# A change to a kernel

A Trainium2 kernel in raw Bass. Each change is traced through the code before it is run; then its result is given, and at the end why.

## The inputs

The reference program's inputs, by name, type and shape:

~~~text
x: float32 [32, 128, 128]
ctx_1024: float32 [32, 128, 128]
L0_xattn_Wq: float32 [128, 128]
L0_xattn_bq: float32 [128]
L0_xattn_Wk: float32 [128, 128]
L0_xattn_bk: float32 [128]
L0_xattn_Wv: float32 [128, 128]
L0_xattn_bv: float32 [128]
L0_xattn_Wo: float32 [128, 128]
L0_xattn_bo: float32 [128]
L0_ffn_conf_w: float32 [8, 128]
L0_ffn_conf_b: float32 [8]
L0_ffn_gate_w: float32 [8, 512, 128]
L0_ffn_up_w: float32 [8, 512, 128]
L0_ffn_down_w: float32 [8, 128, 512]
L0_ffn_wealth: float32 [8]
~~~

## The kernel

This version passes the check below. Parts that the changes do not touch are left out, as marked.

~~~python
import math
from contextlib import ExitStack
import concourse.bass as bass
from concourse import mybir
ALU = mybir.AluOpType
ACT = mybir.ActivationFunctionType
AX_X = mybir.AxisListType.X
F32 = mybir.dt.float32
F16 = mybir.dt.float16
BF16 = mybir.dt.bfloat16
U32 = mybir.dt.uint32
I32 = mybir.dt.int32
# ... lines 13 to 18 left out
def attention_moe_kernel(nc, x_tok, ctx_t, qk_pack, vo_pack, bias_pack, w_pack, out_tok):
    L, NB, D = x_tok.shape
    E, _, I3 = w_pack.shape
    I = I3 // 3
    H, HD = 16, D // 16
    UB = 4
    UNITS = NB // UB
# ... lines 26 to 33 left out
    TOP = 2
# ... lines 35 to 38 left out
    ROW = D + 2
    BLOCKS = (NT * TOP + E * (P - 1)) // P
# ... lines 41 to 44 left out
    FULL = (FULL_UNITS * UT * TOP - E * (TT - 1)) // TT
# ... lines 46 to 56 left out
    assert L == P and D == P and E == UNITS and HD == 8 and L == 2 * CH
    with ExitStack() as ctx:
# ... lines 59 to 116 left out
        x2hat_both = sb("x2hat", [P, 2, UB, P])
        x2hat = [x2hat_both[:, i] for i in range(2)]
# ... lines 119 to 125 left out
        hot = sb("hot", [P, TOP, UB, E])
        chosen = sb("chosen", [P, UB, E], BF16)
        chosen_sum = sb("chosen_sum", [P, E])
        before = sb("before", [P, E], BF16)
# ... lines 130 to 134 left out
        place = sb("place", [P, TOP, UB, E])
        rows_to = [sb(f"rows_to{i}", [P, TOP, UB], U32) for i in range(2)]
        pair_id = sb("pair_id", [P, UB, TOP], U32)
        unit_ids = sb("unit_ids", [P, UB, TOP], U32)
        unit_start = sb("unit_start", [P, UB, TOP], U32)
        token_rows = [sb(f"token_rows{i}", [P, UB, TOP, ROW]) for i in range(2)]
        row_halves = [rows[:].rearrange("p b s r -> p (b s r)").bitcast(F16).rearrange("p (b s r) -> p b s r", b=UB, s=TOP) for rows in token_rows]
        row_ids = [rows[:].rearrange("p b s r -> p (b s r)").bitcast(U32).rearrange("p (b s r) -> p b s r", b=UB, s=TOP) for rows in token_rows]
# ... lines 143 to 217 left out
        BACK = UB * TOP * P
        def back_of(flat):
            return flat.rearrange("p (b s d) -> p b s d", b=UB, s=TOP)
# ... lines 221 to 227 left out
        by_token = nc.dram_tensor("by_token", (NT * TOP, D), F32, kind="Internal").ap()
# ... lines 229 to 282 left out
        row_hi_done = sem("row_hi_done")
        row_lo_done = sem("row_lo_done")
        row_id_done = sem("row_id_done")
        id_next = sem("id_next")
# ... lines 287 to 344 left out
        def units(body, last_body):
            for u in range(UNITS - 1):
                body(u, u % 2)
            last_body(UNITS - 1, (UNITS - 1) % 2)
        DVE_OUTS = [2, 3, 4, 5, 6]
        HALVES = [slice(UNITS * UB - UB, UNITS * UB - UB // 2), slice(UNITS * UB - UB // 2, UNITS * UB)]
        def tiles(engine, step, ahead=0):
# ... lines 352 to 379 left out
        def tail_bank(u):
            return bank[4] if last(u) else bank[7]
        def first(u):
            return isinstance(u, int) and u == 0
        def last(u):
            return isinstance(u, int) and u == UNITS - 1
        @block.sync
        def _(sp):
# ... lines 388 to 437 left out
            def load_tile(i, k):
                if i == 0:
                    sp.wait_ge(full_table, FULL_TABLE)
                    for rows in dispatched:
                        sp.wait_ge(rows, 16 * UB * TOP * FULL_UNITS // 2)
                if i == FULL - 3:
                    pad()
                if i == FULL:
                    sp.wait_ge(padded, 16 * (E + 1))
                    sp.wait_ge(table, ROWS_AT)
                    for rows in dispatched:
                        sp.wait_ge(rows, 16 * NB * TOP // 2)
# ... lines 450 to 454 left out
                sp.dma_start_transpose(xgT[:, k, :, 0:size(i) * P], by_expert_halves[bass.ds(at, size(i) * P), 0:2 * D]).then_inc(xgT_loaded[k], 16)
                sp.dma_start(row_meta[:, i % METAS, 0:size(i)], by_expert[bass.ds(at, size(i) * P), D:D + 2].rearrange("(s p) r -> p s r", s=size(i))).then_inc(meta_loaded[i % METAS], 16)
# ... lines 457 to 463 left out
            def load_last(j):
                i = LAST + j
                at = row_of(i)
                sp.dma_start_transpose(last_xgT[j][:, :, 0:size(i) * P], by_expert_halves[bass.ds(at, size(i) * P), 0:2 * D]).then_inc(last_loaded[j], 16)
                sp.dma_start(last_meta[:, j, 0:size(i)], by_expert[bass.ds(at, size(i) * P), D:D + 2].rearrange("(s p) r -> p s r", s=size(i))).then_inc(last_loaded[j], 16)
# ... lines 469 to 474 left out
            back = by_token.rearrange("(u b t s) d -> u t b s d", u=UNITS, b=UB, s=TOP)
# ... lines 476 to 498 left out
        def _(pool):
            n_made = [0]
            def made(ins):
                ins.then_inc(const_made, 1)
                n_made[0] += 1
                pool.wait_ge(const_made, n_made[0])
            def rstd(mv_done, mv, ve, nm, ve_done, rs, rs_done, shift, shift_done, u):
                pool.wait_ge(mv_done, UB * (u + 1))
                pool.tensor_tensor(nm[:], zero[:], mv[:, :, 0], ALU.subtract).then_inc(ve_done, 1)
                pool.tensor_tensor(ve[:], mv[:, :, 1], eps[:], ALU.add).then_inc(ve_done, 1)
                pool.wait_ge(ve_done, 2 * u + 2)
                pool.tensor_tensor(rs[:], ve[:], minus_half[:], ALU.pow).then_inc(rs_done, 1)
                pool.wait_ge(rs_done, u + 1)
                pool.tensor_tensor(shift[:], nm[:], rs[:], ALU.mult).then_inc(shift_done, 1)
            def front(u):
                if u >= 1:
                    pool.wait_ge(xhat_done, UB * u)
                rstd(mv1_done, mv1, ve1, nm1, ve1_done, rstd1, rstd1_done, shift1, shift1_done, u)
            def tail(u):
                rstd(mv2_done, mv2, ve2, nm2, ve2_done, rstd2, rstd2_done, shift2, shift2_done, u)
            def tail_rows(u, par):
# ... lines 520 to 530 stand in the diff
                        scatter(u, b, s)
            def scatter(u, b, s):
# ... lines 533 to 555 stand in the diff
                    scatter(u - 2, 0, 1)
                    pool.wait_ge(x2T_copied, u)
                    scatter(u - 2, 1, 0)
                    pool.wait_ge(qk_done, 2 * (u + 2))
                    scatter(u - 2, 1, 1)
                    pool.wait_ge(lg_tanh, u)
# ... lines 562 to 573 stand in the diff
            made(pool.memset(eps[:], EPS))
            made(pool.memset(seed_bias[:], SEED_BIAS))
            made(pool.memset(half_one[:], 0.5))
            made(pool.memset(half_scale[:], 0.5 / WSCALE))
            made(pool.memset(zero[:], 0.0))
            made(pool.memset(forbid[:], 0.0))
            for half in range(2):
                rows = slice(half * CH, half * CH + CH)
                made(pool.affine_select(forbid[rows, :], forbid[rows, :], [[1, CH]], ALU.is_ge, LOWEST, base=0, channel_multiplier=-1))
            ones_h = ones[:, 0:H].rearrange("p (r j) -> p r j", r=RG)
            made(pool.affine_select(headsel[:], ones_h, [[-4 * HD, RG], [-HD, 4]], ALU.is_ge, 0.0, base=0, channel_multiplier=1))
            made(pool.affine_select(headsel[:], headsel[:], [[4 * HD, RG], [HD, 4]], ALU.is_ge, 0.0, base=HD - 1, channel_multiplier=-1))
            front(0)
            made(pool.iota(iota8[:], [[1, E]], base=0, channel_multiplier=0, allow_small_or_imprecise_dtypes=True))
            made(pool.memset(ones_b[:], 1.0))
            made(pool.memset(zero_b[:], 0.0))
            made(pool.tensor_copy(ident_b[:], ident[:]))
            made(pool.affine_select(earlier[:], ones_b[:], [[1, P]], ALU.is_gt, 0.0, base=0, channel_multiplier=-1))
            made(pool.iota(region[:], [[REGION, E]], base=0, channel_multiplier=0, allow_small_or_imprecise_dtypes=True))
            made(pool.iota(pair_id[:], [[TOP * L, UB], [1, TOP]], base=0, channel_multiplier=TOP))
            made(pool.iota(full_no[:], [[TB, FULL]], base=0, channel_multiplier=0, allow_small_or_imprecise_dtypes=True))
# ... lines 595 to 605 left out
            made(pool.memset(unit_ids[:], TOP * UT))
            made(pool.memset(unit_start[:], 0))
            made(pool.memset(pad_row[:], 0.0))
            made(pool.memset(pad_row[:, D + 1:D + 2], FAR))
            made(pool.tensor_copy(pad_row[:, D + 1:D + 2].bitcast(U32), pad_row[:, D + 1:D + 2]))
# ... lines 611 to 613 left out
                        least = stored_by(cut, k)
                        pool.memset(least_counts[:, g, k:k + 1], float(least)).then_inc(early_made, 1)
                        pool.memset(more_counts[:, g, k:k + 1], float(stored_by(TILES, k) - least)).then_inc(early_made, 1)
            def biases():
                n = [0]
                def part(ins):
                    ins.then_inc(bias_made, 1)
                    n[0] += 1
                    pool.wait_ge(bias_made, n[0])
                pool.wait_ge(bias_loaded, 16)
                lifted = bias_given[:, 0:QK].rearrange("p (m d) -> p m d", m=2)
                part(pool.tensor_tensor(lifted, lifted, ones[:].unsqueeze(1).to_broadcast([P, 2, P]), ALU.add))
                part(pool.memset(bias_rows[:], 0.0))
                part(pool.tensor_copy(bias_part[0], bias_given))
                part(pool.tensor_copy(bias_rows[0:1, :], bias_part[0][0:1, :]))
                part(pool.tensor_tensor(bias_rest, bias_given, bias_part[0], ALU.subtract))
                part(pool.tensor_copy(bias_part[1], bias_rest))
                part(pool.tensor_copy(bias_rows[32:33, :], bias_part[1][32:33, :]))
                part(pool.tensor_tensor(bias_rest, bias_rest, bias_part[1], ALU.subtract))
                part(pool.tensor_copy(bias_part[0], bias_rest))
# ... lines 634 to 644 stand in the diff
            def tile_step(i, k):
                pool.wait_ge(y_done, blocks(i + 1))
                for s in range(size(i)):
                    number = row_number[:, i % METAS, s, 1:2] if i < LAST else last_number[:, i - LAST, s, 1:2]
                    pool.indirect_dma_start(by_token, bass.IndirectOffsetOnAxis(ap=number, axis=0),
                                            y_sb[:, k, s, :], None, bounds_check=NT * TOP - 1,
                                            oob_is_err=False).then_inc(y_stored[k], 16)
                if i == 2:
                    tail_rows(UNITS - 1, (UNITS - 1) % 2)
                if 5 <= i < 5 + UB:
                    dispatch(UNITS - 1, [i - 5])
            tiles(pool, tile_step)
        @block.scalar
        def _(act):
            def weights(u, par, m):
                act.wait_ge(w_loaded[par][m], 16 * (u // 2) + 16)
                act.activation(w_both[:, u, 0, m * I:(m + 1) * I], w_raw[par][:, m, :], ACT.Copy, scale=WSCALE).then_inc(whi_done, 1)
            def norm(dst, u, rs, shift, done):
                for b in range(UB):
                    act.activation(dst[:, b, :], x_all[:, bass.ds(u * UB + b, 1), :].rearrange("p o d -> p (o d)"),
                                   ACT.Identity, bias=shift[:, b:b + 1], scale=rs[:, b:b + 1]).then_inc(done, 1)
            def front_norm(u):
                act.wait_ge(shift1_done, u + 1)
                if not first(u):
                    act.wait_ge(xT_ps, u)
                norm(xhat, u, rstd1, shift1, xhat_done)
            def tail_norm(u, par):
                act.wait_ge(shift2_done, u + 1)
                if u >= 2:
                    act.wait_ge(row_lo_done, TOP * (u - 1))
                norm(x2hat[par], u, rstd2, shift2, x2hat_done)
            def front_copy_x(u):
                act.wait_ge(xT_ps, u + 1)
                act.activation(xT[:], bank[0][:], ACT.Copy).then_inc(xT_copied, 1)
# ... lines 679 to 692 left out
            def front_keys(u, par, js):
# ... lines 694 to 696 left out
                for j in js:
                    act.activation(Kexp[par][:, :, j, :], kT[:].rearrange("p (c s) -> p c s", s=CH), ACT.Copy,
                                   scale=headmask[:, j:j + 1]).then_inc(kexp_done, 1)
            def z_seed(u):
                act.wait_ge(z_done, UB * (u + 1))
                if first(u):
# ... lines 703 to 711 left out
            def off_scores(u, b):
                act.wait_ge(scores_ps, UB * u + b + 1)
                if b >= 2 or not first(u):
                    act.wait_ge(av_done, UB * u + b - 1)
                act.activation(Pm_banks[b % 2][:, 2:RG, :], scores4[:, 2:RG, 0:2 * SPAN], ACT.Relu).then_inc(off_done, 1)
            def tail_x2(u, par):
                act.wait_ge(x2T_ps, u + 1)
                act.activation(x2T[:], tail_bank(u), ACT.Copy).then_inc(x2T_copied, 1)
            def tail_rows(u, par):
                act.wait_ge(x2hat_done, UB * (u + 1))
                if u >= 2:
                    act.wait_ge(dispatched[par], 16 * UB * TOP * (u // 2))
                act.activation(row_halves[par][:, :, :, 0:D], x2hat[par][:].unsqueeze(2).to_broadcast([P, UB, TOP, D]), ACT.Copy).then_inc(row_hi_done, 1)
# ... lines 725 to 727 left out
            def tail_tanh2(u):
                act.wait_ge(vdiff_done, u + 1)
                if not first(u):
                    act.wait_ge(weights_done, TOP * u)
                act.activation(vtanh[:], vdiff[:], ACT.Tanh, scale=0.5).then_inc(vtanh_done, 1)
            def tail_weights(u, par):
                act.wait_ge(vtanh_done, u + 1)
                for s, sign in enumerate((-1.0, 1.0)):
                    act.activation(token_rows[par][:, :, s, D], vtanh[:], ACT.Identity, bias=half_scale[:],
                                   scale=sign * 0.5 / WSCALE).then_inc(weights_done, 1)
            def body(u, par):
                if first(u):
                    off_scores(u, 0)
                for m in range(3):
                    weights(u, par, m)
                if not first(u):
                    off_scores(u, 0)
                if u + 1 < PLAIN:
                    front_neg(u + 1, 0)
                front_exp(u + 1, 0)
                front_norm(u + 1)
                off_scores(u, 1)
                front_keys(u + 1, 1 - par, range(2))
                front_copy_x(u + 1)
                if not first(u):
                    tail_norm(u - 1, 1 - par)
                off_scores(u, 2)
                if u + 1 < PLAIN:
                    front_neg(u + 1, 1)
                if not first(u):
                    tail_x2(u - 1, 1 - par)
                front_exp(u + 1, 1)
                z_seed(u)
                if not first(u):
                    tail_tanh1(u - 1)
                front_keys(u + 1, 1 - par, range(2, 4))
                off_scores(u, 3)
                z_series(u)
                if not first(u):
# ... lines 767 to 774 stand in the diff
                z_seed(u)
# ... lines 776 to 785 stand in the diff
            act.activation(exp_warm[:], ones[:, 0:1], ACT.Exp)
            front_norm(0)
            act.wait_ge(const_dve, 5)
            front_neg(0, 0)
            front_copy_x(0)
            front_exp(0, 0)
            front_neg(0, 1)
            front_exp(0, 1)
            front_keys(0, 0, range(1))
            units(body, last_body)
            def results(i, kk):
                act.wait_ge(y_ps, i + 1)
                if i < LAST:
                    act.wait_ge(meta_loaded[i % METAS], 16 * (i // METAS) + 16)
                else:
                    act.wait_ge(last_loaded[i - LAST], 32)
                if at_least(i, 4):
                    act.wait_ge(y_stored[kk], stored_before(i))
                for s in range(size(i)):
                    act.activation(y_sb[:, kk, s, :], bank[6 + kk % 2][:, s * P:(s + 1) * P], ACT.Copy,
# ... lines 806 to 813 left out
            def high(i, k, q):
# ... lines 815 to 818 left out
                act.activation(hid_hi[:, k % 2, slot, :], hid[:, slot, :], ACT.Copy).then_inc(hi_done, 1)
            def tile_step(i, k):
# ... lines 821 to 835 left out
                if i == 3:
                    tail_rows(UNITS - 1, (UNITS - 1) % 2)
# ... lines 838 to 844 left out
            def copy_out(u):
                act.wait_ge(sum_ps, u + 1)
                act.activation(x_all[:, u * UB:(u + 1) * UB, :].rearrange("p b d -> p (b d)"), bank[u], ACT.Copy).then_inc(act_out_done, 1)
# ... lines 848 to 861 left out
        def _(dve):
# ... lines 863 to 906 left out
            def front_z(u, par):
                if not first(u):
                    dve.wait_ge(o_done, u)
                for b in range(UB):
                    cols = slice(b * L, (b + 1) * L)
                    dve.tensor_tensor_scan(Z[:, cols], ones[:], qT[par][:, cols], 0.0, ALU.mult, ALU.subtract).then_inc(z_done, 1)
# ... lines 913 to 921 left out
            def mask_scores(u, b):
                dve.wait_ge(scores_ps, UB * u + b + 1)
                if b >= 2 or not first(u):
                    dve.wait_ge(av_done, UB * u + b - 1)
                dve.tensor_scalar(Pm_banks[b % 2][:, 0:2, :], scores4[:, 0:2, 0:2 * SPAN], 0.0, None, ALU.max).then_inc(diag_done, 1)
            def tail_o(u, par):
                dve.wait_ge(av_done, UB * (u + 1))
                dve.wait_ge(rz_done, u + 1)
                dve.tensor_tensor(oT[:], bank[6][:], Z[:], ALU.mult).then_inc(o_done, 1)
# ... lines 931 to 934 left out
            def tail_bids(u):
                dve.wait_ge(lg_tanh, u + 1)
                if first(u):
# ... lines 938 to 945 left out
                dve.tensor_tensor(vdiff[:], top[:, :, 1], top[:, :, 0], ALU.subtract).then_inc(vdiff_done, 1)
            def tail_choose(u):
# ... lines 948 to 952 left out
                        dve.wait_ge(router, step[0])
                for b in range(UB):
                    done(dve.max_index(topi[:, b, :], top[:, b, :], bids[:, b, :]), wait=(b == UB - 1))
                for s in range(TOP):
                    done(dve.tensor_tensor(hot[:, s], iota8[:].unsqueeze(1).to_broadcast([P, UB, E]),
                                           topi[:, :, s:s + 1].to_broadcast([P, UB, E]), ALU.is_equal), wait=(s == 1))
                done(dve.tensor_tensor(chosen[:], hot[:, 0], hot[:, 1], ALU.add))
            def tail_place(u):
                dve.wait_ge(rank_ps, u + 1)
                for g, (_, under) in enumerate(GROUPS):
                    if u == under:
                        dve.tensor_tensor(early_to[:, g, :], tail_bank(u)[0:1, 96:96 + E], region[0:1, :], ALU.add).then_inc(early_counts, 1)
                dve.tensor_tensor(rank[:], tail_bank(u)[:, 64:64 + UB * E].rearrange("p (b e) -> p b e", b=UB),
                                  region[:].unsqueeze(1).to_broadcast([P, UB, E]), ALU.add).then_inc(placing, 1)
                dve.tensor_reduce(chosen_sum[:], chosen[:].rearrange("p b e -> p e b"), AX_X, ALU.add).then_inc(placing, 1)
                dve.wait_ge(placing, 3 * u + 2)
                dve.tensor_tensor(place[:], hot[:], rank[:].unsqueeze(1).to_broadcast([P, TOP, UB, E]), ALU.mult).then_inc(placing, 1)
                dve.tensor_tensor(before[:], before[:], chosen_sum[:], ALU.add).then_inc(before_done, 1)
                dve.wait_ge(placing, 3 * u + 3)
                if u >= 2:
# ... lines 973 to 978 stand in the diff
                dve.scalar_tensor_tensor(w_both[:, u, 1, cols], w_raw[par][:, m, :], WSCALE, w_both[:, u, 0, cols], ALU.mult, ALU.subtract).then_inc(wlo_done, 1)
            n_full = [0]
            def full_entry(ins):
                ins.then_inc(full_table, 1)
                n_full[0] += 1
                dve.wait_ge(full_table, n_full[0])
            row_bits = P.bit_length() - 1
            def full_segments():
                dve.wait_ge(full_ps, 1)
                full_entry(dve.tensor_copy(full_u[:], bank[0][0:1, 0:E]))
                full_entry(dve.tensor_scalar(full_u[:], full_u[:], row_bits + 1, 1, ALU.logical_shift_right, ALU.logical_shift_left))
                full_entry(dve.tensor_copy(full[:], full_u[:]))
                full_entry(dve.tensor_tensor_scan(full_to[:], ones[0:1, 0:E], full[:], 0.0, ALU.mult, ALU.add))
                full_entry(dve.scalar_tensor_tensor(full_step[:], full[:], float(-P), region[0:1, 1:2].to_broadcast([1, E]), ALU.mult, ALU.add))
            def full_tiles():
                each_full = [1, FULL, E]
                full_entry(dve.tensor_tensor(full_passed[:], full_no[:].unsqueeze(2).to_broadcast(each_full), full_to[:].unsqueeze(1).to_broadcast(each_full), ALU.is_ge))
                full_entry(dve.tensor_tensor(full_rows, full_passed[:], full_step[:].unsqueeze(1).to_broadcast(each_full), ALU.mult))
                full_entry(dve.tensor_reduce(full_row[:], full_rows, AX_X, ALU.add))
                full_entry(dve.scalar_tensor_tensor(row_at[:, 0:FULL], full_no[:], float(P), full_row[:], ALU.mult, ALU.add))
# ... lines 999 to 1008 left out
            def table_taken():
                entry(dve.tensor_scalar(taken_to[:, 1:1 + E], full_to[:], float(TB * FULL), None, ALU.min))
                entry(dve.tensor_tensor(taken[:], taken_to[:, 1:1 + E], taken_to[:, 0:E], ALU.subtract))
                entry(dve.scalar_tensor_tensor(seg_base[:, 0:E], taken[:], float(P), seg_base[:, 0:E], ALU.mult, ALU.add))
            def table_segments():
# ... lines 1014 to 1019 left out
                entry(dve.tensor_tensor(seg[:, 0:E], seg[:, 0:E], taken[:], ALU.subtract))
            def table_steps():
                entry(dve.tensor_tensor_scan(seg_to[:], ones[0:1, 0:SEGS], seg[:], 0.0, ALU.mult, ALU.add))
                entry(dve.scalar_tensor_tensor(seg_base[:, E:SEGS], seg[:, 0:E], float(P), seg_base[:, 0:E], ALU.mult, ALU.add))
                entry(dve.tensor_tensor(seg_step[:], seg_base[:, 1:SEGS + 1], seg_base[:, 0:SEGS], ALU.subtract))
# ... lines 1025 to 1063 left out
            def body(u, par):
                if first(u):
                    mask_scores(u, 0)
                    front_v(0, 0)
                else:
                    tail_o(u - 1, 1 - par)
                front_v(u + 1, 1 - par)
                if not first(u):
                    mask_scores(u, 0)
                    tail_x1(u - 1)
                    tail_stats(u - 1)
                    tail_aggregate(u - 1)
                elu_k(u + 1, 1 - par)
                mask_scores(u, 1)
                front_z(u, par)
                for m in range(3):
                    weights(u, par, m)
                mask_scores(u, 2)
                if u + 2 < UNITS:
                    dve.wait_ge(shift1_done, u + 2)
                    front_stats(u + 2, par)
                    front_aggregate(u + 2)
                elu_q(u + 1, 1 - par)
                front_zerr(u)
                if not first(u):
                    tail_bids(u - 1)
                    tail_choose(u - 1)
                mask_scores(u, 3)
                front_rz(u)
                if not first(u):
                    tail_place(u - 1)
            def last_body(u, par):
                tail_o(u - 1, 1 - par)
                mask_scores(u, 0)
                tail_x1(u - 1)
                tail_stats(u - 1)
                tail_aggregate(u - 1)
                mask_scores(u, 1)
                front_z(u, par)
                full_segments()
                mask_scores(u, 2)
                front_zerr(u)
                mask_scores(u, 3)
# ... lines 1107 to 1116 stand in the diff
                    dve.tensor_scalar(Kexp[0][:, :, j, :], kT[:].rearrange("p (c s) -> p c s", s=CH), headmask[:, j:j + 1], None,
                                      ALU.mult).then_inc(kexp_done, 1)
            dve.memset(Vexp[0][:], 0.0)
            front_stats(0, 0)
            front_aggregate(0)
            dve.wait_ge(qk_loaded, 16)
            for b_c, b_n, b_1 in ((bk_c, bk_neg, bk_one), (bq_c, bq_neg, bq_one)):
                dve.tensor_scalar(b_n[:], b_c, -1.0, None, ALU.mult).then_inc(const_dve, 1)
                dve.tensor_scalar(b_1[:], b_c, 1.0, None, ALU.add).then_inc(const_dve, 1)
            dve.wait_ge(const_made, N_EARLY)
            dve.tensor_reduce(headmask[:], headsel[:].rearrange("p r j -> p j r"), AX_X, ALU.add).then_inc(const_dve, 1)
            dve.memset(Vexp[1][:], 0.0)
            dve.wait_ge(const_dve, 5)
            elu_k(0, 0)
            first_keys(range(1, 4))
            elu_q(0, 0)
            dve.wait_ge(shift1_done, 1)
            front_stats(1, 1)
            front_aggregate(1)
            dve.wait_ge(const_loaded, 16)
# ... lines 1137 to 1143 stand in the diff
                dve.wait_ge(up_ps, step + 1)
                if at_least(i, 1):
                    dve.wait_ge(lo_done, step - 1)
                dve.scalar_tensor_tensor(hid[:, slot, :], bank[2 + slot], 1.0 / WSCALE, silu[:, slot, :],
                                         ALU.mult, ALU.mult).then_inc(hid_done, 1)
            def low(i, k, q):
                slot = half_slot(i, q)
                dve.wait_ge(hi_done, blocks(i) + q + 1)
                dve.tensor_tensor(hid_lo[:, k % 2, slot, :], hid[:, slot, :], hid_hi[:, k % 2, slot, :], ALU.subtract).then_inc(lo_done, 1)
            def tile_step(i, k):
                hidden(i, k, 0)
# ... lines 1155 to 1160 stand in the diff
                    if i == 4 and q == 0:
                        tail_bids(UNITS - 1)
                if i == 0:
                    tail_stats(UNITS - 1)
                    tail_aggregate(UNITS - 1)
                if i == 1:
                    table_taken()
                if i == 4:
                    tail_choose(UNITS - 1)
                if i == 6:
                    tail_place(UNITS - 1)
                if i == 8:
                    table_segments()
                if i == 9:
                    table_steps()
                if i == 10:
                    table_rows()
                if i == 11:
                    table_columns()
                if i == 18:
# ... lines 1181 to 1209 left out
        def _(pe):
            def front_transpose_x(u):
                pe.wait_ge(xhat_done, UB * (u + 1))
                if not first(u):
# ... lines 1214 to 1243 left out
            def scores(u, par, b):
                if b >= 1 or not first(u):
# ... lines 1246 to 1258 left out
                            rows = slice(32 * r, 32 * r + 32)
                            ins = pe.matmul(scores4[:, r, j * SPAN + at:j * SPAN + at + n], Kexp[par][rows, c, 2 * j:2 * j + 2, :],
                                            qT[par][rows, c * CH:c * CH + n], start=False, stop=True, skip_group_check=True)
                ins.then_inc(scores_ps, 1)
            def values(u, par, b):
                if b == 0:
                    pe.wait_ge(vexp_done, 2 * (u + 1))
                    if not first(u):
                        pe.wait_ge(o_done, u)
                pe.wait_ge(diag_done, UB * u + b + 1)
                pe.wait_ge(off_done, UB * u + b + 1)
                for h in range(2):
                    c = 2 * b + h
                    at, n = (0, L) if h == 0 else (L, CH)
                    for j in range(2):
                        for r in range(RG):
                            ins = pe.matmul(bank[6][32 * r:32 * r + 32, c * CH:c * CH + n], Vexp[par][:, c, 2 * r:2 * r + 2, :].rearrange("p g k -> p (g k)")[:, 16 * j:16 * j + 32],
                                            Pm[:, b % 2, 2 * r + j, at:at + n],
                                            start=(b == 0 and h == 0 and j == 0), stop=(h == 1 and j == 1), skip_group_check=True)
                ins.then_inc(av_done, 1)
            def full_count():
# ... lines 1280 to 1286 stand in the diff
                pe.matmul(tail_bank(u).rearrange("p (b d) -> p b d", b=UB), ones_b[:], bias_rows[:, QK:QK + P].unsqueeze(1).to_broadcast([P, UB, P]),
                          start=True, stop=False, skip_group_check=True)
                pe.wait_ge(o_done, u + 1)
                for b in range(UB):
                    ins = pe.matmul(tail_bank(u)[:, b * P:(b + 1) * P], oT[:, b * L:(b + 1) * L], Wo_s, start=False, stop=True, skip_group_check=True)
                ins.then_inc(ao_ps, 1)
            def tail_x2(u, par):
                pe.wait_ge(x2hat_done, UB * (u + 1))
                for b in range(UB):
                    ins = pe.transpose(tail_bank(u)[:, b * L:(b + 1) * L], x2hat[par][:, b, :], ident[:])
                ins.then_inc(x2T_ps, 1)
            def tail_logits(u):
                pe.wait_ge(x2T_copied, u + 1)
                pe.matmul(tail_bank(u)[:, 0:UB * E].rearrange("p (b e) -> p b e", b=UB), ones_b[:], bias_rows[:, QK + P:BIAS].unsqueeze(1).to_broadcast([P, UB, E]),
                          start=True, stop=False, skip_group_check=True)
                for b in range(UB):
                    ins = pe.matmul(tail_bank(u)[:, b * E:(b + 1) * E], x2T[:, b * L:(b + 1) * L], confT, start=False, stop=True, skip_group_check=True)
                ins.then_inc(lg_ps, 1)
            def tail_rank(u):
                pe.wait_ge(router, ROUTER * u + ROUTER)
                if not first(u):
                    pe.wait_ge(before_done, u)
                ps = tail_bank(u)[:, 64:64 + UB * E]
                if any(u == under for _, under in GROUPS):
                    pe.matmul(tail_bank(u)[:, 96:96 + E], ones_b[:], before[:], start=True, stop=True, skip_group_check=True)
                pe.matmul(ps, earlier[:], chosen[:].rearrange("p b e -> p (b e)"), start=True, stop=False, skip_group_check=True)
                for b in range(UB - 1):
                    pe.matmul(ps[:, (b + 1) * E:].rearrange("p (n e) -> p n e", e=E), ones_b[:],
                              chosen[:, b:b + 1, :].to_broadcast([P, UB - 1 - b, E]), start=False, stop=False, skip_group_check=True)
                pe.matmul(ps.rearrange("p (b e) -> p b e", b=UB), ones_b[:], before[:].unsqueeze(1).to_broadcast([P, UB, E]),
                          start=False, stop=True, skip_group_check=True).then_inc(rank_ps, 1)
            def zeros(n, begin, into=6):
                for _ in range(n):
                    pe.matmul(bank[into].rearrange("p (b t) -> p b t", b=UB), zero_b[:], ones_b[:].unsqueeze(1).to_broadcast([P, UB, P]),
                              start=begin, stop=True, skip_group_check=True)
            def body(u, par):
                if not first(u):
                    tail_out(u - 1)
                front_project_k(u + 1, 1 - par)
                if first(u):
                    front_values(1, 1)
                scores(u, par, 1)
                values(u, par, 0)
                front_transpose_x(u + 1)
                scores(u, par, 2)
                front_project_q(u + 1)
                if not first(u):
                    tail_x2(u - 1, 1 - par)
                values(u, par, 1)
                if not first(u):
                    tail_logits(u - 1)
                scores(u, par, 3)
                if u < UNITS - 2:
                    front_values(u + 2, par)
                values(u, par, 2)
                if not first(u):
                    tail_rank(u - 1)
                values(u, par, 3)
                scores(u + 1, 1 - par, 0)
            def last_body(u, par):
                full_count()
                tail_out(u - 1)
                zeros(4, True)
                scores(u, par, 1)
                values(u, par, 0)
                zeros(3, False)
                scores(u, par, 2)
                values(u, par, 1)
                scores(u, par, 3)
                zeros(6, False)
                tail_x2(u - 1, 1 - par)
                values(u, par, 2)
# ... lines 1359 to 1366 stand in the diff
            pe.wait_ge(qk_loaded, 16)
            front_project_k(0, 0)
            pe.wait_ge(const_loaded, 16)
            front_values(0, 0)
            front_transpose_x(0)
            front_project_q(0)
            pe.wait_ge(const_made, N_ZERO)
            zeros(11, True, into=5)
            pe.wait_ge(const_made, N_IDENT)
            scores(0, 0, 0)
            pe.wait_ge(const_dve, 5)
            pe.wait_ge(const_made, N_MADE)
            units(body, last_body)
            def all_count():
                pe.wait_ge(before_done, UNITS)
                pe.matmul(tail_bank(UNITS - 1)[:, 96:96 + E], ones_b[:], before[:], start=True, stop=True).then_inc(count_ps, 1)
            def weights_of(i, col, at):
                if size(i) == TB:
                    return w_flat[:, bass.ds(col + at, P)], w_flat[:, bass.ds(col + W1 + at, P)]
                held = single_w[single_of(i)]
# ... lines 1387 to 1427 left out
                            pe.matmul(ps, hid_hi[:, k % 2, slot, h], low, start=False, stop=False, skip_group_check=True)
                    pe.wait_ge(lo_done, blocks(i) + q + 1)
                    for c in chunks:
                        high, _ = weights_of(i, col, 2 * I + c * P)
                        for s in range(size(i)):
                            ps = bank[6 + k % 2][:, s * P:(s + 1) * P]
                            h = slice((c % per) * n + s * P, (c % per) * n + (s + 1) * P)
                            ins = pe.matmul(ps, hid_lo[:, k % 2, slot, h], high, start=False, stop=(c == IC - 1), skip_group_check=True)
                ins.then_inc(y_ps, 1)
            def load_cols(i, n):
                _, cols = nc.values_load_multi_w_load_instructions(
                    cols_at[0:1, bass.ds(i, n + 1)], engines=(mybir.EngineType.PE,), min_val=0, max_val=(E - 1) * COLS,
                    skip_runtime_bounds_check_because="the table holds min(column, (E - 1) * COLS)")
                return cols
            def tile_steps(i, n, cols, following):
                for j in range(n):
                    k = (i + j) % 4
                    gate_up(i + j, k, cols[1 + j])
                    if j == n - 1 and following:
                        if i + n == FULL:
# ... lines 1448 to 1453 stand in the diff
                    if at_least(i + j, 1):
                        down(i + j - 1, (k - 1) % 4, cols[j])
                    if i + j == 2:
                        tail_x2(UNITS - 1, (UNITS - 1) % 2)
                    if i + j == 3:
                        tail_logits(UNITS - 1)
                    if i + j == 7:
                        all_count()
                return more if following else None
            TURN = 8
            assert FULL % TURN == 0 and TILES % TURN == 0
            pe.wait_ge(wlo_done, 3 * E)
            pe.wait_ge(full_table, FULL_TABLE)
            held_cols = load_cols(0, TURN)
            for i in range(0, TILES, TURN):
                held_cols = tile_steps(i, TURN, held_cols, TURN if i + TURN < TILES else 0)
            down(TILES - 1, (TILES - 1) % 4, None)
            pe.wait_ge(silu_done, blocks(TILES))
            for u in (0, 1):
                pe.wait_ge(y_loaded[u], 16)
# ... lines 1474 to 1512 left out
~~~

## The check

Each version is built for the chip and then run in the instruction-level simulator with its race detector on. The run must end, and the outputs must be finite and agree with the reference within bounds. A version can fail by a data race, a semaphore race, a deadlock, NaN or inf, wrong values, a read of memory that it has not written, or a refusal by the build. The simulator fills memory that was never written with NaN and refuses most reads of bytes that still belong to an earlier tile. The race detector takes semaphore waits and drains, with what follows from them, as order. Queue order serves between TensorE's matmuls and transposes, except in the row-tile case below; on another engine it does not order a compute instruction's write after an earlier compute instruction's read, whatever the distance. It also counts as data races, when nothing orders them, two engines on one PSUM bank and 32-partition quadrant, reads included; two matmuls from different row tiles of one tiling mode into one bank and quadrant; and two Pool instructions in which different Q7 cores both read or both write the same 16 partitions, the cores being counted from each operand's start partition. A wait on an engine's compute instruction covers its earlier compute instructions. Most reads of SBUF or PSUM bytes last written under another tensor's name are refused, padding included.

## Change 1, to the kernel above

~~~diff
--- before.py
+++ after.py
@@ -520,11 +520,17 @@
                 pool.wait_ge(row_hi_done, u + 1)
                 for s in range(TOP):
                     pool.tensor_tensor(row_halves[par][:, :, s, D:2 * D], x2hat[par][:], row_halves[par][:, :, s, 0:D], ALU.subtract).then_inc(row_lo_done, 1)
+                tail_ids(u, par)
+            def first_low(u, par):
+                pool.wait_ge(row_hi_done, u + 1)
+                pool.tensor_tensor(row_halves[par][:, :, 0, D:2 * D], x2hat[par][:], row_halves[par][:, :, 0, 0:D], ALU.subtract).then_inc(row_lo_done, 1)
+            def tail_ids(u, par):
                 if not first(u):
                     pool.wait_ge(id_next, u)
                 pool.tensor_tensor(row_ids[par][:, :, :, D + 1], pair_id[:], unit_start[:], ALU.add).then_inc(row_id_done, 1)
             def dispatch(u, batches):
                 if 0 in batches:
+                    pool.wait_ge(row_lo_done, TOP * (u + 1))
                     rows_ready(u)
                 for b in batches:
                     for s in range(TOP):
@@ -533,23 +539,19 @@
                 pool.indirect_dma_start(by_expert, bass.IndirectOffsetOnAxis(ap=rows_to[u % 2][:, s, b:b + 1], axis=0),
                                         token_rows[u % 2][:, b, s, :], None).then_inc(dispatched[u % 2], 16)
             def rows_ready(u):
-                pool.wait_ge(row_lo_done, TOP * (u + 1))
                 pool.wait_ge(weights_done, TOP * (u + 1))
                 pool.wait_ge(rows_to_done, u + 1)
                 pool.wait_ge(row_id_done, u + 1)
                 pool.tensor_tensor(unit_start[:], unit_start[:], unit_ids[:], ALU.add).then_inc(id_next, 1)
             def body(u, par):
-                if not last(u):
-                    front(u + 1)
                 if u >= 2:
                     tail_rows(u - 2, par)
-                if last(u):
-                    dispatch(u - 2, [0])
                 if not first(u):
                     tail(u - 1)
                 if u == UNITS - 2:
                     dispatch(u - 2, range(UB))
-                elif u >= 2 and not last(u):
+                elif u >= 2:
+                    pool.wait_ge(row_lo_done, TOP * (u - 1))
                     rows_ready(u - 2)
                     scatter(u - 2, 0, 0)
                     pool.wait_ge(off_done, UB * u + 3)
@@ -562,12 +564,25 @@
                     scatter(u - 2, 2, 0)
                     pool.wait_ge(top_done, UB * u)
                     scatter(u - 2, 2, 1)
+                    front(u + 2)
                     pool.wait_ge(off_done, UB * u + 4)
                     scatter(u - 2, 3, 0)
                     pool.wait_ge(av_done, UB * u + 4)
                     scatter(u - 2, 3, 1)
-                elif u >= 2:
-                    dispatch(u - 2, [1, 2, 3])
+                else:
+                    front(u + 2)
+            def last_body(u, par):
+                first_low(u - 2, par)
+                tail_ids(u - 2, par)
+                rows_ready(u - 2)
+                scatter(u - 2, 0, 0)
+                scatter(u - 2, 1, 0)
+                tail(u - 1)
+                for b in range(2, UB):
+                    scatter(u - 2, b, 0)
+                pool.wait_ge(row_lo_done, TOP * (u - 1))
+                for b in range(UB):
+                    scatter(u - 2, b, 1)
             made(pool.memset(ones[:], 1.0))
             made(pool.affine_select(ident[:], ones[:], [[1, P]], ALU.is_equal, 0.0, base=0, channel_multiplier=-1))
             made(pool.memset(minus_half[:], -0.5))
@@ -634,11 +649,13 @@
                 part(pool.tensor_copy(bias_rows[64:65, :], bias_part[0][64:65, :]))
                 assert n[0] == N_BIAS, n[0]
             counts()
-            body(0, 0)
+            front(1)
             biases()
-            for u in range(1, UNITS):
+            for u in range(UNITS - 1):
                 body(u, u % 2)
-            tail_rows(UNITS - 2, (UNITS - 2) % 2)
+            last_body(UNITS - 1, (UNITS - 1) % 2)
+            pool.wait_ge(row_hi_done, UNITS - 1)
+            tail_ids(UNITS - 2, (UNITS - 2) % 2)
             dispatch(UNITS - 2, range(UB - 1))
             tail(UNITS - 1)
             dispatch(UNITS - 2, range(UB - 1, UB))
@@ -767,8 +784,12 @@
                     tail_tanh2(u - 1)
                     tail_rows(u - 1, 1 - par)
                     tail_weights(u - 1, 1 - par)
+            def second_low(u, par):
+                act.wait_ge(row_lo_done, TOP * u + 1)
+                act.activation(row_halves[par][:, :, 1, D:2 * D], row_halves[par][:, :, 0, D:2 * D], ACT.Copy).then_inc(row_lo_done, 1)
             def last_body(u, par):
                 off_scores(u, 0)
+                second_low(u - 2, par)
                 for m in range(3):
                     weights(u, par, m)
                 off_scores(u, 1)
@@ -776,10 +797,10 @@
                 off_scores(u, 2)
                 tail_norm(u - 1, 1 - par)
                 off_scores(u, 3)
+                tail_rows(u - 1, 1 - par)
                 tail_x2(u - 1, 1 - par)
                 z_series(u)
                 tail_tanh1(u - 1)
-                tail_rows(u - 1, 1 - par)
                 tail_tanh2(u - 1)
                 tail_weights(u - 1, 1 - par)
             act.wait_ge(const_made, 1)
@@ -973,6 +994,9 @@
                     dve.wait_ge(dispatched[u % 2], 16 * UB * TOP * (u // 2))
                 with nc.allow_low_precision(reason="a row's number is a whole number, exact in any of the types"):
                     dve.tensor_reduce(rows_to[u % 2][:], place[:], AX_X, ALU.add).then_inc(rows_to_done, 1)
+            def tail_low(u, par, s):
+                dve.wait_ge(row_hi_done, u + 1)
+                dve.tensor_tensor(row_halves[par][:, :, s, D:2 * D], x2hat[par][:], row_halves[par][:, :, s, 0:D], ALU.subtract).then_inc(row_lo_done, 1)
             def weights(u, par, m):
                 dve.wait_ge(whi_done, 3 * u + m + 1)
                 cols = slice(m * I, (m + 1) * I)
@@ -1107,10 +1131,12 @@
                 full_tiles()
                 for m in range(3):
                     weights(u, par, m)
+                for s in range(TOP):
+                    tail_low(u - 1, 1 - par, s)
                 front_rz(u)
+                tail_o(u, par)
                 tail_bids(u - 1)
                 tail_choose(u - 1)
-                tail_place(u - 1)
             def first_keys(js):
                 dve.wait_ge(qk_done, 1)
                 for j in js:
@@ -1137,7 +1163,6 @@
             dve.tensor_scalar(wealth_half[:], wealth_b, 0.5, None, ALU.mult).then_inc(const_dve, 1)
             dve.wait_ge(const_made, N_MADE)
             units(body, last_body)
-            tail_o(UNITS - 1, (UNITS - 1) % 2)
             def hidden(i, k, q):
                 step, slot = blocks(i) + q, half_slot(i, q)
                 dve.wait_ge(silu_done, step + 1)
@@ -1155,6 +1180,7 @@
                 if size(i) == TB:
                     hidden(i, k, 1)
                 if i == 0:
+                    tail_place(UNITS - 2)
                     tail_x1(UNITS - 1)
                 for q in range(size(i)):
                     low(i, k, q)
@@ -1280,7 +1306,7 @@
                 pe.wait_ge(before_done, FULL_UNITS)
                 pe.matmul(bank[0][:, 0:E], ones_b[:], before[:], start=True, stop=True).then_inc(full_ps, 1)
             def tail_out(u):
-                if not first(u):
+                if not first(u) and not last(u):
                     pe.wait_ge(rows_to_done, u)
                 if first(u):
                     pe.wait_ge(bias_made, N_BIAS)
@@ -1359,8 +1385,6 @@
                 values(u, par, 3)
                 tail_logits(u - 1)
                 zeros(12, True, into=5)
-                tail_rank(u - 1)
-                zeros(6, True, into=5)
             pe.wait_ge(const_made, 2)
             for _ in range(8):
                 pe.matmul(bank[5][:, 0:P], ident[:], ident[:], start=True, stop=True)
@@ -1448,6 +1472,7 @@
                             pe.wait_ge(table, TABLE)
                         more = load_cols(i + n, following)
                     if i + j == 0:
+                        tail_rank(UNITS - 2)
                         tail_out(UNITS - 1)
                     if i + j == 6:
                         tail_rank(UNITS - 1)
~~~

### Trace

1. The hunks in order.
- Pool `tail_rows` loses its id half to `tail_ids`; `first_low` does slot 0 only. `dispatch` gains the `row_lo_done` wait that `rows_ready` loses.
- Pool `body` drops `front(u + 1)` for a later `front(u + 2)`; a new `last_body` scatters unit UNITS-3 slot by slot.
- Pool start: `front(1)`, biases, bodies 0..UNITS-2, `last_body`, then `row_hi_done` and `tail_ids(UNITS-2)`.
- ACT: `second_low` copies slot 0's low half to slot 1; `tail_rows` moves ahead of `tail_x2`.
- DVE: `tail_low` for UNITS-2; `tail_o(UNITS-1)` moves into `last_body`; `tail_place(UNITS-2)` moves to tile 0.
- PE: the last `tail_out` drops `rows_to_done`; `tail_rank(UNITS-2)` moves into tile 0; six zero matmuls go.
UNITS = 8 is used below for illustration.

2. Fronts. `front(0)` and `front(1)` come before the loop. Body 0 takes the `else` and runs `front(2)`, body 1 `front(3)`, body 2 `front(4)`, up to body 5 `front(7)`. Body 6 takes `dispatch(4, range(UB))` and no front. Each unit is done exactly once.

3. Can the later fronts lock? `front(4)` in body 2 waits for `xhat_done` 4*UB, given by ACT's `front_norm(3)` in body 2, which needs `shift1_done` 4 from `front(3)` in Pool body 1. It also needs `mv1_done` from DVE body 2, where the `shift1_done` wait ahead of `front_aggregate(4)` is for 4. The `top_done` wait ahead of it needs DVE's `tail_bids(1)`, also body 2 and after that aggregate. Nothing in those parts needs `shift1_done` 5; ACT asks for it in body 3. In body 0, DVE's wait for `shift1_done` 2 is met by `front(1)`. No cycle appears.

4. Overwrites by the moved fronts: `rstd1` and `shift1` are read by `norm`, and `pool.wait_ge(xhat_done, UB * u)` stands first in `front`. For `rstd2`, `tail(6)` in `last_body` follows `first_low(5)`, whose wait `row_hi_done` 6 follows `tail_norm(5)` on ACT. `tail(7)` follows the explicit `pool.wait_ge(row_hi_done, UNITS - 1)`. That explicit line replaces the wait lost with `tail_rows(UNITS - 2)`.

5. `row_lo_done` now has three incrementing engines. Can a wait be met by the wrong one? Pool `tail_rows` 0..4 gives 10; `first_low(5)` gives 11; ACT waits for TOP*5+1 = 11 and `second_low` gives 12. DVE's `tail_low(6)` waits for `row_hi_done` 7, incremented by ACT's `tail_rows(6)`, queued after `second_low`; a wait on that instruction covers the earlier ACT ones. So 13 and 14 follow 12. Pool's `tail_rows(7)` at tile 2 follows Pool's own wait for 14 in `dispatch(6, ...)`. The increments are totally ordered, and the waits for 11, 12 and 14 each name one of them.

6. Slot 0 scatters of unit 5 go out with no `row_lo_done` wait. Has Pool's own low half landed? `tail_ids(5)` comes after `first_low(5)` on Pool, and `rows_ready` has `pool.wait_ge(row_id_done, u + 1)`. That wait covers the earlier Pool instruction, so the DMA reads finished bytes. The hi half is covered by `row_hi_done`, the weights and targets by `weights_done` and `rows_to_done`. Slot 1 waits for `row_lo_done` 12, which is `second_low`.

7. `second_low` writes slot 1 columns D:2D while DMAs read slot 0: disjoint bytes. The old dispatch from that buffer, unit 3, was waited for by ACT's `tail_rows(5)` in body 6. Copying the low half gives the same number that the subtraction gave, since both slots hold the same hi half. `tail_low(6)` reads `x2hat` and hi through `row_hi_done`, which comes after ACT's `x2hat_done` and `dispatched` waits; its overwrite of unit 4's bytes is therefore ordered. Its operands are SBUF tensors starting on partition 0, legal for VectorE.

8. Is `x2hat` overwritten too early? `tail_norm(7)` waits for `row_lo_done` TOP*6 = 12, which implies `first_low(5)` finished reading. `tail_norm(6)` waits for 10, `tail_rows(4)`.

9. Cycle search in the last bodies. ACT `second_low` needs Pool `first_low(5)`, which needs only body-6 work. ACT `tail_norm(6)` needs Pool `tail(6)`, after two slot 0 scatters and no wait on ACT's last body; `mv2_done` comes from DVE's early `tail_aggregate(6)`. ACT `tail_rows(6)` then frees DVE `tail_low`. Mask steps precede `tail_low` on DVE, so PE can reach `values(u, par, 3)`. `tail_o(7)` needs `av_done` and `rz_done`, both available before `tail_bids(6)`. The body of `front_rz` is left out.

10. The moved rank. PE runs `gate_up(0)`, then `tail_rank(6)`, then `tail_out(7)`. DVE runs its `hidden` steps, `tail_place(6)`, `tail_x1(7)`: the same order. `gate_up(0)` needs tile 0, whose loads need only FULL_UNITS units scattered. PE's `full_count` waits for `before_done` FULL_UNITS when only units up to 5 have been placed, so Pool's `last_body` suffices. Pool's `dispatch(6, ...)` waits for `rows_to_done` 7 from tile 0; nothing in tile 0 needs that dispatch.

11. Bank 7: `tail_rank(6)` writes it and DVE's `tail_place(6)` reads it. The next user is `down(1)` at step 2, into `bank[6 + k % 2]`. `down(0)` at step 1 waits for `lo_done` of tile 0, and `low` follows `tail_place(6)` on DVE, so the read is finished. Earlier ACT reading of the logits lies behind `router`.

12. Dropped `rows_to_done` on `tail_out(7)`: it guarded bank 7, but `tail_bank(7)` is bank 4. PE's `router` wait in `tail_rank(6)`, just ahead, covers DVE through `tail_choose(6)`, thus `front_rz` and `tail_o(7)` too. Bank 4's score readers are covered by the `off_done` and `diag_done` waits in `values`. Bank 6, read by `tail_o(7)`, is rewritten by `down(0)` only after the `o_done` wait in `tail_out(7)`.

13. State carried by `tail_place(6)`: `before` was read by `full_count` earlier, and `full_segments` waited for `full_ps`. `hot` is next written in `tail_choose(7)` at i = 4, after `placing` waits. `row_ids` for unit 6 are written after `id_next` 6, from `rows_ready(5)`. No order is missing here.

14. Weighing: no fault is found. The riskiest access is the slot 0 scatter in `last_body`, closed by `pool.wait_ge(row_id_done, u + 1)`; the shared `row_lo_done` is closed by the `row_hi_done` chain. The unprinted remainder of `front_rz` and `z_series` leaves a small doubt about a cycle. The forecast is that the version passes.

Verdict before the run: it passes the check (chance of passing: 83 in 100).

### Result

The version passed the check. It also gave the right result on a Trainium2 chip.

## Why change 1 passed

A near version failed with a data race:

~~~text
RaceCondition: Single-core race (core 0)
WRITE(token_rows0) without proper synchronization with prior op READ(token_rows0) that updates dispatched0 to 272, but this WRITE only waited on dispatched0 >= 256. The prior op is SDMA packets on SWDGE queue 0 (qPoolDynamic) engines 0,1,2,3,4,5,6,7,8,9,10,11,12,13,14,15 (#32 on engine 0).
Prior Instruction I-1567 :  PL DMACopy out=[dt.float32@by_expert_set:[[130, 35072], [1, 130]]] in=[dt.float32@token_rows0_set:[[1040, 128], [1, 130]], dt.uint32@rows_to0_set:[[8, 128], [1, 1]], R[Pool_last_index_1565]] queue=qPoolDynamic mode=Copy oob_is_err=True cce_op=AluOpType.bypass single_packet=False ant_dge_precooked=False  update:S[dispatched0]+=16
[cut]
~~~

From that version to this one:

~~~diff
--- before.py
+++ after.py
@@ -655,4 +655,5 @@
                 body(u, u % 2)
             last_body(UNITS - 1, (UNITS - 1) % 2)
+            pool.wait_ge(row_hi_done, UNITS - 1)
             tail_ids(UNITS - 2, (UNITS - 2) % 2)
             dispatch(UNITS - 2, range(UB - 1))
~~~

The easiest break is the id write for unit UNITS - 2 into `token_rows[0]`. Before the change, `tail_rows` ran `pool.wait_ge(row_hi_done, u + 1)` before writing the ids. The split moves the ids into `tail_ids`, whose own wait, `id_next`, is there for `unit_start` and does not cover the scatters of unit UNITS - 4. The new `pool.wait_ge(row_hi_done, UNITS - 1)` restores the lost order: ACT increments `row_hi_done` in `tail_rows` only after `act.wait_ge(dispatched[par], 16 * UB * TOP * (u // 2))`.

The near version differs by that line alone. Its message says a write to `token_rows0` waited only for `dispatched0 >= 256`, without synchronization with the read of a scatter that raises it to 272. One unit adds 16*4*2 = 128, so 256 is two even units and 272 is the first scatter of the third. Taking UNITS as 8, that is unit 4, and unit 6's ACT wait is 384. The message does not name the writer; `tail_ids(UNITS - 2)` is likely, being the instruction just behind the missing wait.

The rule, from the check, is that waits and drains, with what follows from them, make order; here queue order on Pool does not order the compute instruction's id write after the earlier scatter's read. The Trainium skill's DMA page agrees in substance: only the full completion count shows that a DMA is done.

The trace in hindsight. The forecast was right, but its central risk was only partly reached. Step 4 quoted the deciding line and said it "replaces the wait lost with `tail_rows(UNITS - 2)`", yet used it for `rstd2`, where `dispatch`'s `row_lo_done` wait of 14 already serves. Step 13 tested the unit 6 id write against `id_next` alone, and step 14 chose another access as riskiest. Step 10 inferred a bound on FULL_UNITS from the order of the code, and step 12 assumed the bank behind `scores4`; both definitions lie in left-out lines. The result settles the doubt about a cycle through `front_rz` and `z_series`.

To carry over. When a helper is split and one write moves into a piece without the original's first wait, check at each call site which wait still shows that the earlier DMA reads of that buffer have finished.
